# A change to a kernel

A Trainium2 kernel in Tile. Each change is traced through the code before it is run; then its result is given, and at the end why.

## The reference

~~~python
import numpy as np
import jax
import jax.numpy as jnp
def _softmax(x, axis=-1):
    return jax.nn.softmax(x, axis=axis)
def _gelu(x):
    return jax.nn.gelu(x, approximate=True)
def _silu(x):
    return jax.nn.silu(x)
def _sigmoid(x):
    return jax.nn.sigmoid(x)
def _layernorm(x, axis=-1, eps=1e-05):
    m = jnp.mean(x, axis=axis, keepdims=True)
    v = jnp.var(x, axis=axis, keepdims=True)
    return (x - m) / jnp.sqrt(v + eps)
def _scatter_add(tgt, idx, src, axis=0):
    return tgt.at[idx].add(src)
def _segment_sum(src, seg, n):
    return jax.ops.segment_sum(src, seg, n)
kernel_name = 'mk_flamingo_gated_d1_seqx_r4_7792cc'
def setup_inputs(seed: int=0):
    np.random.seed(seed)
    _w = jnp.asarray
    def _rec_inputs():
        import jax
        import jax.numpy as jnp
        _rk = jax.random.key(seed)
        x = -0.0003929 + 0.9999 * jax.random.normal(jax.random.fold_in(_rk, 1), (16, 128, 1024), jnp.float32)
        _lenS = 128 - jax.random.randint(jax.random.fold_in(_rk, 7), (16,), 0, max(1, 128 // 4) + 1, jnp.int32)
        _lenS2 = 128 - jax.random.randint(jax.random.fold_in(_rk, 8), (16,), 0, max(1, 128 // 4) + 1, jnp.int32)
        _ctx_4096P = jax.random.normal(jax.random.fold_in(_rk, 11), (16, 16, 1024), jnp.float32)
        _ctx_4096c = jax.random.dirichlet(jax.random.fold_in(_rk, 511), 0.3 * jnp.ones((16,), jnp.float32), (16, 128))
        _ctx_4096t = jnp.einsum('bsk,bkd->bsd', _ctx_4096c, _ctx_4096P)
        _ctx_4096t = _ctx_4096t * jax.lax.rsqrt(jnp.mean(jnp.square(_ctx_4096t)) + 1e-12) * 0.953939
        ctx_4096 = 2.81802e-05 + 1.00001 * (_ctx_4096t + 0.3 * jax.random.normal(jax.random.fold_in(_rk, 611), (16, 128, 1024), jnp.float32))
        _g = jax.random.normal(jax.random.fold_in(_rk, 9001), (2, 1), jnp.float32)
        _g = jnp.sign(_g) * jnp.maximum(jnp.abs(_g), 1.0) + (_g == 0) * 1.0
        g_xattn = _g[0]
        g_ffn = _g[1]
        return (x, ctx_4096, g_xattn, g_ffn)
    x, ctx_4096, g_xattn, g_ffn = _rec_inputs()
    def _L0_xattn_setup():
        import jax, jax.numpy as jnp
        import numpy as np
        EMBED = 1024
        HEADS = 32
        GROUP = 4
        KV_HEADS = HEADS // GROUP
        HEAD_DIM = EMBED // HEADS
        B, S = (2, 512)
        key = jax.random.key(seed)
        ks = jax.random.split(key, 7)
        scale = 0.02
        return {'queries': jax.random.normal(ks[0], (B, S, EMBED), dtype=jnp.float32), 'keys': jax.random.normal(ks[1], (B, S, EMBED), dtype=jnp.float32), 'values': jax.random.normal(ks[2], (B, S, EMBED), dtype=jnp.float32), 'Wq': jax.random.normal(ks[3], (EMBED, EMBED), dtype=jnp.float32) * scale, 'Wk': jax.random.normal(ks[4], (EMBED, KV_HEADS * HEAD_DIM), dtype=jnp.float32) * scale, 'Wv': jax.random.normal(ks[5], (EMBED, KV_HEADS * HEAD_DIM), dtype=jnp.float32) * scale, 'Wo': jax.random.normal(ks[6], (EMBED, EMBED), dtype=jnp.float32) * scale}
    _L0_xattn_all = _L0_xattn_setup()
    _L0_xattn_in = {k: v for k, v in _L0_xattn_all.items() if k in ('Wq', 'Wk', 'Wv', 'Wo')}
    del _L0_xattn_all
    def _L0_ffn_setup():
        import jax, jax.numpy as jnp
        import numpy as np
        D = 1024
        F = 2752
        B, S = (4, 512)
        key = jax.random.key(seed)
        k_x, k_g, k_u, k_d = jax.random.split(key, 4)
        scale = 0.02
        return {'x': jax.random.normal(k_x, (B, S, D), dtype=jnp.float32), 'W_gate': jax.random.normal(k_g, (F, D), dtype=jnp.float32) * scale, 'W_up': jax.random.normal(k_u, (F, D), dtype=jnp.float32) * scale, 'W_down': jax.random.normal(k_d, (D, F), dtype=jnp.float32) * scale}
    _L0_ffn_all = _L0_ffn_setup()
    _L0_ffn_in = {k: v for k, v in _L0_ffn_all.items() if k in ('W_gate', 'W_up', 'W_down')}
    del _L0_ffn_all
    return {'x': x, 'ctx_4096': ctx_4096, 'g_xattn': g_xattn, 'g_ffn': g_ffn, 'L0_xattn_Wq': _L0_xattn_in['Wq'], 'L0_xattn_Wk': _L0_xattn_in['Wk'], 'L0_xattn_Wv': _L0_xattn_in['Wv'], 'L0_xattn_Wo': _L0_xattn_in['Wo'], 'L0_ffn_W_gate': _L0_ffn_in['W_gate'], 'L0_ffn_W_up': _L0_ffn_in['W_up'], 'L0_ffn_W_down': _L0_ffn_in['W_down']}
def reference(x, ctx_4096, g_xattn, g_ffn, L0_xattn_Wq, L0_xattn_Wk, L0_xattn_Wv, L0_xattn_Wo, L0_ffn_W_gate, L0_ffn_W_up, L0_ffn_W_down):
    import jax
    import jax.numpy as jnp
    def _L0_xattn_ref(queries, keys, values, Wq, Wk, Wv, Wo):
        import jax, jax.numpy as jnp
        import numpy as np
        EMBED = 1024
        HEADS = 32
        GROUP = 4
        KV_HEADS = HEADS // GROUP
        HEAD_DIM = EMBED // HEADS
        B, S = (2, 512)
        b, s, _ = queries.shape
        q = (queries @ Wq).reshape(b, s, KV_HEADS, GROUP, HEAD_DIM)
        k = (keys @ Wk).reshape(b, s, KV_HEADS, HEAD_DIM)
        v = (values @ Wv).reshape(b, s, KV_HEADS, HEAD_DIM)
        scale = 1.0 / jnp.sqrt(jnp.asarray(HEAD_DIM, dtype=q.dtype))
        scores = jnp.einsum('bqhgd,bkhd->bhgqk', q, k) * scale
        attn = jax.nn.softmax(scores, axis=-1)
        out = jnp.einsum('bhgqk,bkhd->bqhgd', attn, v)
        out = out.reshape(b, s, EMBED)
        return out @ Wo
    def _L0_ffn_ref(x, W_gate, W_up, W_down):
        import jax, jax.numpy as jnp
        import numpy as np
        D = 1024
        F = 2752
        B, S = (4, 512)
        out_shape = x.shape[:-1] + (W_down.shape[0],)
        xt = x.reshape(-1, x.shape[-1])
        up = xt @ W_up.T
        gate = jax.nn.silu(xt @ W_gate.T)
        y = gate * up @ W_down.T
        return y.reshape(out_shape)
    x = x + jnp.tanh(g_xattn[0]) * _L0_xattn_ref(_layernorm(x, axis=-1), ctx_4096, ctx_4096, L0_xattn_Wq, L0_xattn_Wk, L0_xattn_Wv, L0_xattn_Wo)
    x = x + jnp.tanh(g_ffn[0]) * _L0_ffn_ref(_layernorm(x, axis=-1), L0_ffn_W_gate, L0_ffn_W_up, L0_ffn_W_down)
    return x
_drawn_inputs = setup_inputs
def setup_inputs(seed=0):
    import zlib
    import numpy as np
    out = dict(_drawn_inputs(seed))
    spreads = {}
    factors = {}
    for name, (base, spread) in spreads.items():
        noise = np.random.default_rng([zlib.crc32(name.encode()), seed]).standard_normal(out[name].shape)
        drawn = base * np.exp(spread * noise) if base else spread * noise
        out[name] = jnp.asarray(drawn.astype(out[name].dtype))
    for name, factor in factors.items():
        out[name] = (out[name] * factor).astype(out[name].dtype)
    return out
~~~

## The kernel

This version passes the check below.

~~~python
import math
from contextlib import ExitStack
import concourse.bass as bass
import concourse.tile as tile
from concourse import bass_isa, mybir
from concourse._compat import with_exitstack
from concourse.bass import ts
from concourse.masks import make_identity
F32 = mybir.dt.float32
F32R = mybir.dt.float32r
AF = mybir.ActivationFunctionType
ALU = mybir.AluOpType
PSUM = bass.MemoryType.PSUM
DRAM = bass.MemoryType.DRAM
P = 128
NTOK = 2048
D = 1024
KT = D // P
FF = 2752
NFT = 22
KV = 8
G = 4
HD = 32
TB = 512
ONES = 16
VW = 2 * HD + ONES
NBLK = NTOK // TB
BPB = TB // P
EPS = 1e-5
SCALE = 1.0 / math.sqrt(HD)
KQ = KT // 2
NGRP = NTOK // (2 * TB)
CHUNKS = (range(0, 8), range(8, 16), range(16, 22))
BANK = {1: "x", 2: "y", 3: "z", 4: "x", 5: "z", 6: "x", 7: "x"}
ORDER = (1, 5, 6, 2, 7, 3, 4)
QUARTERS = ("m6", "m7", "m3", "m4")
MOST, REST, ALL = slice(0, TB // 2), slice(TB // 2, TB), slice(0, TB)
FIRST = ((1, ALL), (2, ALL), (6, MOST), (5, MOST), (7, MOST), (5, REST), (6, REST), (7, REST), (3, ALL), (4, ALL))
LEAD = 27
RATE = 1.08
@with_exitstack
def flamingo_kernel(ctx: ExitStack, tc: tile.TileContext, x, ctxt, gx, gf, wqkv, wo, wgu, wd, out):
    nc = tc.nc
    def pool(name, side=None, space=None):
        kw = {"name": name, "bufs": 1}
        if side:
            kw["side"] = side
        if space:
            kw["space"] = space
        return tc.tile_pool(**kw)
    cst = ctx.enter_context(pool("cst", "left"))
    dr = ctx.enter_context(pool("dr", None, DRAM))
    mA = ctx.enter_context(pool("mA", "right"))
    fx = ctx.enter_context(pool("fx", "right"))
    ident = cst.tile([P, P], F32, name="ident")
    make_identity(nc, ident)
    mhalf = cst.tile([P, 1], F32, name="mhalf")
    nc.gpsimd.memset(mhalf, -0.5)
    gate = cst.tile([P, 2], F32, name="gate")
    nc.scalar.dma_start(gate[:, 0:1], gx.partition_broadcast(P))
    nc.scalar.dma_start(gate[:, 1:2], gf.partition_broadcast(P))
    tg = cst.tile([P, 3], F32, name="tg")
    def gates():
        nc.scalar.activation(tg[:, 0:2], gate, AF.Tanh)
        nc.vector.tensor_scalar(tg[:, 2:3], tg[:, 1:2], -1.0, None, ALU.mult)
    qd, kd, vd = ([None] * NBLK for _ in range(3))
    for t in range(NBLK):
        qd[t] = dr.tile([KV // 2, 2, HD, 2 * G, TB], F32, name=f"qd{t}")
        kd[t] = dr.tile([3, HD, KV, TB], F32, name=f"kd{t}")
        vd[t] = dr.tile([TB, KV * VW], F32, name=f"vd{t}")
    od, rd, x1d = ([None] * (NTOK // P) for _ in range(3))
    for b in range(NTOK // P):
        od[b] = dr.tile([KV // 2, VW, 2, G, P], F32, name=f"od{b}")
        rd[b] = dr.tile([KV // 2, 2, G, P], F32, name=f"rd{b}")
        x1d[b] = dr.tile([P, D], F32, name=f"x1d{b}")
    hd = [[dr.tile([BPB, P, len(c), 2 * P], F32, name=f"hd{i}{g}") for g in range(NGRP)] for i, c in enumerate(CHUNKS)]
    def f32(a):
        return a.bitcast(F32)
    def split(h, l, src):
        nc.scalar.copy(h, src)
        nc.vector.tensor_tensor(l, src, f32(h), ALU.subtract)
    def mm3(ps, lh, ll, rh, rl, first, last):
        nc.tensor.matmul(ps, lh, rh, start=first, stop=False)
        nc.tensor.matmul(ps, lh, rl, start=False, stop=False)
        nc.tensor.matmul(ps, ll, rh, start=False, stop=last)
    def moments(st, i, half):
        if st is None:
            st = cst.tile([P, 2, 6], F32, name="bst", tag="bst", bufs=2)
        nc.vector.bn_stats(st[:, i, :], half)
        return st
    rs_ = cst.tile([P, NTOK // P], F32, name="rs_")
    nb_ = cst.tile([P, NTOK // P], F32, name="nb_")
    def layernorm(st, b):
        mv = cst.tile([P, 2], F32, name="mv", tag="mv", bufs=2)
        nc.vector.bn_aggr(mv, st)
        ve = cst.tile([P, 1], F32, name="ve", tag="ve", bufs=2)
        nc.vector.tensor_scalar(ve, mv[:, 1:2], EPS, None, ALU.add)
        nm = cst.tile([P, 1], F32, name="nm", tag="nm", bufs=2)
        nc.vector.tensor_scalar(nm, mv[:, 0:1], -1.0, None, ALU.mult)
        rs, nb = rs_[:, b : b + 1], nb_[:, b : b + 1]
        nc.gpsimd.tensor_tensor(rs, ve, mhalf, ALU.pow)
        nc.gpsimd.tensor_tensor(nb, nm, rs, ALU.mult)
        return rs, nb
    def projections(pp, early, ps_, quarters, hooks):
        seq = [(g, u) for g in range(NGRP) for u in (8, 9, 10, 11, *range(8))]
        ready, at, raws = [], [0], {}
        def room(g=1):
            if g == 0:
                return early.tile([P, D], F32, name="first", tag="first", bufs=8)
            return pp.tile([P, D], F32, name="raw4", tag="raw4", bufs=4)
        def bank():
            return ps_.tile([P, TB], F32, name="mm", tag="mm", bufs=4)
        def pieces(i):
            return (slice(0, D // 2), slice(D // 2, D)) if i == 0 else (slice(0, D),)
        def wload(i):
            if i < len(seq):
                raws[i] = room()
                for s in pieces(i):
                    nc.sync.dma_start(raws[i][:, s], wqkv[seq[i][1]][:, s])
        def wsplit():
            i = at[0]
            if i < len(seq):
                wh = pp.tile([P, D], F32R, name="wh", tag="wh", bufs=2)
                wl = pp.tile([P, D], F32R, name="wl", tag="wl", bufs=2)
                for s in pieces(i):
                    split(wh[:, s], wl[:, s], raws[i][:, s])
                raws.pop(i)
                ready.append((wh, wl))
                at[0] += 1
                if i >= 3:
                    wload(i + 1)
        ctx_, craws = {}, {}
        def ctx_load(g, i):
            if g < NGRP and i < 2 * KQ:
                a, k = divmod(i, KQ)
                craws[i] = room(g)
                nc.sync.dma_start(
                    craws[i].rearrange("p (k t) -> p k t", k=2),
                    ctxt[ts(k, 2 * P), ts(2 * g + a, TB)].rearrange("(k p) t -> p k t", p=P),
                )
        def ctx_split(g, i):
            if g < NGRP:
                a, k = divmod(i, KQ)
                if k % 2 == 0:
                    n = QUARTERS[2 * a + k // 2]
                    ctx_[g, a, k // 2] = mA.tile([P, 2, KQ, TB], F32R, name=n, tag=n)
                c = ctx_[g, a, k // 2]
                s = slice(2 * (k % 2), 2 * (k % 2) + 2)
                split(c[:, 0, s], c[:, 1, s], craws.pop(i).rearrange("p (k t) -> p k t", k=2))
        xs, xn = {}, {}
        def xn_room():
            e = [
                fx.tile([P, KQ, TB], F32R, name="raw", tag="raw", bufs=2),
                fx.tile([P, KQ, TB], F32R, name="raw", tag="raw", bufs=2),
                fx.tile([P, KQ, TB], F32R, name="sum", tag="sum"),
                fx.tile([P, KQ, TB], F32R, name="sta", tag="sta"),
            ]
            o = [pp.tile([P, KQ, TB], F32R, name=f"xn{i}", tag=f"xn{i}") for i in range(4)]
            return [[z[0:2], z[2:4]] for z in (e, o)]
        def x_load(b, g=0):
            xs[b] = room(g)
            nc.sync.dma_start(xs[b], x[ts(b, P), :])
        def stats(b):
            st = moments(None, 0, xs[b][:, :512])
            layernorm(moments(st, 1, xs[b][:, 512:]), b)
        def normed(b):
            nc.vector.tensor_scalar(xs[b], xs[b], rs_[:, b : b + 1], nb_[:, b : b + 1], ALU.mult, ALU.add)
        def transposed(b):
            x_ = xs.pop(b)
            hl = xn[b // (2 * BPB)][b // BPB % 2]
            for h in range(2):
                pt = bank().rearrange("p (i t) -> p i t", t=P)
                for i in range(4):
                    nc.tensor.transpose(pt[:, i, :], x_[:, ts(4 * h + i, P)], ident)
                split(hl[0][h][:, :, ts(b % BPB, P)], hl[1][h][:, :, ts(b % BPB, P)], pt)
        def evacuate(ps, *dst):
            e = pp.tile([P, 2, TB], F32R, name="e", tag="e", bufs=2)
            split(e[:, 0, :], e[:, 1, :], ps)
            for z in dst:
                src = f32(e[:, : z.shape[0]])
                nc.sync.dma_start(z.rearrange("s d h t -> (d h) s t"), src)
        vt = pp.tile([P, 2, KV, VW], F32R, name="vt")
        one = cst.tile([P, 1], F32, name="one")
        nc.gpsimd.memset(one, 1.0)
        for i in range(2):
            nc.gpsimd.tensor_copy(vt[:, i, :, HD : HD + ONES], one.unsqueeze(2).to_broadcast([P, KV, ONES]))
        def wo_load(i):
            z, k = i // 2, 2 * (i % 2)
            r = KQ * (z % 2) + k
            craws[i] = room()
            nc.sync.dma_start(
                craws[i].rearrange("p (k t) -> p k t", k=2), wo[r : r + 2, :, ts(z // 2, TB)].rearrange("k p d -> p k d")
            )
        def wo_split(i):
            z, k = i // 2, 2 * (i % 2)
            n = QUARTERS[z]
            if k == 0:
                quarters[n] = mA.tile([P, 2, KQ, TB], F32R, name=n, tag=n)
            m = quarters[n]
            split(m[:, 0, k : k + 2], m[:, 1, k : k + 2], craws.pop(i).rearrange("p (k t) -> p k t", k=2))
        todo = {}
        def at_step(g, q, *fns):
            todo.setdefault((g, q), []).extend(fns)
        def step(g, q):
            for fn in todo.pop((g, q), []):
                fn()
        n = 2 * BPB
        QS = 16
        T0 = (11, 12, 13, 14, 16, 17, 18, 19)
        for g in range(NGRP):
            for q in (0, 6, 8, 14, 16, 22, 24, 30, 32, 38, 40, 46):
                at_step(g, q, wsplit)
            for i in range(n):
                b = g * n + i
                if g == 0:
                    q = T0[i]
                    at_step(0, q - 1, lambda b=b: normed(b))
                    at_step(0, q, lambda b=b: transposed(b), lambda b=b: x_load(n + b))
                    at_step(0, QS + 3 + i, lambda b=b: (stats(n + b), xs.pop(n + b)))
                else:
                    q = 2 * i + 2
                    at_step(1, q - 2, lambda b=b: normed(b))
                    at_step(1, q, lambda b=b: transposed(b))
                    if i + 3 < n:
                        at_step(1, q, lambda b=b: x_load(b + 3, 1))
            if g == 0:
                at_step(0, 5, gates)
                for i in range(n):
                    at_step(0, T0[i] - 3, lambda i=i: stats(i))
                for i in range(n):
                    at_step(0, QS + 11 + 2 * i, lambda i=i: ctx_load(1, i))
                    at_step(0, QS + 14 + 2 * i if i < n - 1 else QS + 27, lambda i=i: ctx_split(1, i))
                for i in range(3):
                    at_step(0, QS + 29 + i, lambda b=n + i: x_load(b, 1))
            else:
                for i in range(n):
                    at_step(1, QS - 2 + 2 * i, lambda i=i: wo_load(i))
                    at_step(1, QS + 1 + 2 * i, lambda i=i: wo_split(i))
                for q, fns in hooks.items():
                    at_step(1, QS + q, *fns)
        wload(0)
        for i in range(KQ):
            ctx_load(0, i)
        wload(1)
        for i in range(KQ, n):
            ctx_load(0, i)
        wload(2)
        wload(3)
        wsplit()
        for i in range(KQ):
            ctx_split(0, i)
        for b in range(KQ):
            x_load(b)
        for i in range(KQ, n):
            at_step(0, i - KQ + 1, lambda i=i: ctx_split(0, i), lambda i=i: x_load(i))
        for g in range(NGRP):
            xn[g] = xn_room()
            q = 0
            wk = []
            for a in range(2):
                for f in range(2):
                    if a == 0:
                        wk.append(ready.pop(0))
                    wh, wl = wk[f]
                    ps = bank()
                    for k in range(KT):
                        if k % 4 == 0:
                            step(g, q)
                            q += 1
                        c = ctx_[g, a, k // 4]
                        mm3(
                            ps, wh[:, ts(k, P)], wl[:, ts(k, P)], c[:, 0, k % 4], c[:, 1, k % 4], k == 0, k == KT - 1
                        )
                        if k == 3:
                            yield
                    z = kd[2 * g + a][:, ts(f, HD // 2)]
                    evacuate(ps, z[1:3], z[0:1])
                    yield
            wv = []
            for a in range(2):
                acc = [bank() for _ in range(2)]
                acc = [acc[b // 2][:, ts(b % 2, 256)] for b in range(BPB)]
                for h in range(2):
                    if a == 0:
                        wv.append(ready.pop(0))
                    wh, wl = wv[h]
                    c = ctx_[g, a, h]
                    for b in range(BPB):
                        if b % 2 == 0:
                            step(g, q)
                            q += 1
                        for k in range(KQ):
                            s = ts(k, 256)
                            mm3(
                                acc[b], c[:, 0, k, ts(b, P)], c[:, 1, k, ts(b, P)], wh[:, s], wl[:, s],
                                h == k == b % 2 == 0, h == 1 and k == KQ - 1 and b % 2 == 1,
                            )
                        if b % 2:
                            if h == 1:
                                for i in range(2):
                                    pv = acc[b - 1 + i].rearrange("p (h d) -> p h d", d=HD)
                                    split(vt[:, i, :, HD + ONES :], vt[:, i, :, :HD], pv)
                                nc.sync.dma_start(
                                    vd[2 * g + a][ts(b // 2, 2 * P), :].rearrange("(i p) c -> p i c", p=P),
                                    f32(vt).rearrange("p i h d -> p i (h d)"),
                                )
                            yield
            use = {}
            order = [(f + d, a) for f in (0, 2, 4, 6) for a in range(2) for d in range(2)]
            for f, a in order:
                if f not in use:
                    use[f] = ready.pop(0)
                wh, wl = use[f]
                xh, xl = xn[g][a]
                ps = bank()
                for k in range(KT):
                    h, kk = divmod(k, 4)
                    if kk == 0:
                        step(g, q)
                        q += 1
                    mm3(ps, wh[:, ts(k, P)], wl[:, ts(k, P)], xh[h][:, kk], xl[h][:, kk], k == 0, k == KT - 1)
                    if k == 3:
                        yield
                evacuate(ps, qd[2 * g + a][f // 2, :, ts(f % 2, HD // 2)])
                yield
    def attention(ap, ps_, cells, gap, lags, npr, nq, nb):
        units = [(m, j) for m in range(len(cells)) for j in range(2)]
        ks, vs, qs, ss, pr, mx, ph, pl, po = ({} for _ in range(9))
        done = {}
        later = {}
        def load_k(m):
            if m < len(cells):
                t, c, b = cells[m]
                bt = ts(b, P)
                ks[m] = ap.tile([96, 2, P], F32R, name="ks", tag="ks", bufs=2)
                h = slice(2 * c, 2 * c + 2)
                nc.sync.dma_start(f32(ks[m]), kd[t].rearrange("s d h t -> (s d) h t")[:, h, bt])
        def load_v(m):
            if m < len(cells):
                t, c, b = cells[m]
                vs[m] = ap.tile([P, 2, VW], F32R, name="vta", tag="vta", bufs=2)
                nc.sync.dma_start(
                    f32(vs[m]).rearrange("p h d -> p (h d)"), vd[t][ts(b, P), 2 * c * VW : (2 * c + 2) * VW]
                )
        def load_q(m):
            if m < len(cells):
                t, c, b = cells[m]
                qs[m] = ap.tile([96, 2 * G, P], F32R, name="qs", tag="qs", bufs=nq)
                src = qd[t][c, :, :, :, ts(b, P)]
                nc.sync.dma_start(f32(qs[m][: 2 * HD]), src.rearrange("s d h t -> (s d) h t"))
                nc.sync.dma_start(f32(qs[m][2 * HD :]), src[0])
        def scores(n):
            m, j = units[n]
            ss[n] = ps_.tile([P, TB], F32, name="sc", tag="sc", bufs=nb)
            nc.tensor.matmul(ss[n], ks[m][:, j, :], qs[m][:, ts(j, G)], start=True, stop=True)
            if j == 1:
                ks.pop(m)
                load_k(m + 2)
                qs.pop(m)
                load_q(m + nq)
        def take(n):
            pr[n] = ap.tile([P, TB], F32, name="pr", tag="pr", bufs=npr)
            nc.scalar.copy(pr[n], ss.pop(n))
            mx[n] = ap.tile([P, TB], F32, name="mx", tag="mx")
            nc.gpsimd.partition_all_reduce(mx[n], pr[n], P, bass_isa.ReduceOp.max)
        def shift(n):
            nc.vector.tensor_tensor(pr[n], pr[n], mx.pop(n), ALU.subtract)
        def expo(n):
            nc.scalar.activation(pr[n], pr[n], AF.Exp, scale=SCALE)
            ph[n] = ap.tile([P, TB], F32R, name="ph", tag="ph", bufs=2)
            nc.scalar.copy(ph[n], pr[n])
        def rest(n):
            pl[n] = ap.tile([P, TB], F32R, name="pl", tag="pl", bufs=2)
            nc.vector.tensor_tensor(pl[n], pr.pop(n), f32(ph[n]), ALU.subtract)
        def gather(n):
            m, j = units[n]
            po[n] = ps_.tile([P, TB], F32, name="av", tag="av", bufs=nb)
            nc.tensor.matmul(po[n][:VW], vs[m][:, j, :], ph.pop(n), start=True, stop=False)
            nc.tensor.matmul(po[n][:VW], vs[m][:, j, :], pl.pop(n), start=False, stop=True)
            if j == 1:
                vs.pop(m)
                load_v(m + 2)
        def leave(n, i):
            m, j = units[n]
            t, c, b = cells[m]
            os_ = ap.tile([VW, G, P], F32, name="os", tag="os", bufs=nb)
            copy = nc.vector.tensor_copy if gap == 1 and n % 2 else nc.scalar.copy
            copy(os_.rearrange("p g t -> p (g t)"), po.pop(n)[:VW])
            bb, k = t * BPB + b, 2 * c + j
            nc.sync.dma_start(od[bb][k % 4, :, k // 4], os_)
            done[bb] = done.get(bb, 0) + 1
            if done[bb] == KV:
                rc = ap.tile([P, 32], F32, name="rc", tag="rc", bufs=2)
                def fetch():
                    nc.sync.dma_start(rc, od[bb][:, HD].rearrange("k z g (r x) -> k (z g r) x", x=32))
                def invert():
                    nc.vector.reciprocal(rc, rc)
                    nc.sync.dma_start(rd[bb].rearrange("k z g (r x) -> (k z g r) x", x=32), rc)
                later.setdefault(i + gap, []).append(fetch)
                later.setdefault(i + 4 * gap, []).append(invert)
        for m in range(2):
            load_k(m)
            load_q(m)
        for m in range(2):
            load_v(m)
        for m in range(2, nq):
            load_q(m)
        for _ in range(4):
            yield
        n_units = len(units)
        steps = dict(zip((scores, take, shift, expo, rest, gather, leave), lags))
        order = (gather, scores, take, shift, expo, rest, leave) if gap == 1 else (rest, shift, scores, take, gather, leave, expo)
        last = (n_units - 1) * gap + max(lags)
        i = 0
        while i <= last or later:
            for fn in later.pop(i, []):
                fn()
            for fn in order:
                n = i - steps[fn]
                if n >= 0 and n % gap == 0 and n // gap < n_units:
                    n //= gap
                    if fn is leave:
                        leave(n, i)
                    else:
                        fn(n)
            yield
            i += 1
    fp = mB = psB = None
    def stile(i):
        n = "abc"[i]
        return (fx if i == 0 else fp).tile([P, 2, 2, KQ, P], F32R, name=f"st{n}", tag=f"st{n}")
    class Outer:
        def __init__(self, g):
            self.g = g
            self.raw, self.rr, self.o, self.xr, self.st = ({} for _ in range(5))
        def load(self, i):
            if i >= 2 * BPB:
                return
            b = self.g * 2 * BPB + i
            raw = fx.tile([P, 2, KV, P], F32, name="raw", tag="raw", bufs=2)
            for i_, d in enumerate((slice(HD + ONES, VW), slice(0, HD))):
                src = od[b][:, d].rearrange("k d z g t -> k d (z g t)")
                nc.sync.dma_start(raw[:, i_].rearrange("p h t -> p (h t)"), src)
            rr = fx.tile([P, 2, KV, P], F32, name="sum", tag="sum")[:, 0]
            row = rd[b].rearrange("k z g t -> k (z g t)").unsqueeze(1).to_broadcast([KV // 2, HD, KV * P])
            nc.sync.dma_start(rr.rearrange("p h t -> p (h t)"), row)
            self.raw[i], self.rr[i] = raw, rr
        def rows(self, i):
            if i >= 2 * BPB:
                return
            b = self.g * 2 * BPB + i
            self.xr[i] = []
            for j in range(2):
                c = fp.tile([P, TB], F32, name="c", tag="c", bufs=5)
                nc.sync.dma_start(c, x[ts(b, P), ts(j, TB)])
                self.xr[i].append(c)
        def norm(self, i):
            raw = self.raw[i]
            nc.vector.tensor_tensor(raw[:, 0], raw[:, 0], raw[:, 1], ALU.add)
            nc.vector.tensor_tensor(raw[:, 0], raw[:, 0], self.rr.pop(i), ALU.mult)
        def part(self, i):
            raw = self.raw.pop(i)
            o = stile((i + 1) % 3 if i else 0)
            split(o[:, 0].rearrange("p h k t -> p (h k) t"), o[:, 1].rearrange("p h k t -> p (h k) t"), raw[:, 0])
            self.o[i] = o
        def product(self, i, cb, j, before=(None, None)):
            o = self.o[i]
            ps = psB.tile([P, TB], F32, name=f"b{'xz'[j]}", tag=f"b{'xz'[j]}", bufs=2)
            for h in range(2):
                if before[h]:
                    before[h]()
                w = cb[QUARTERS[2 * j + h]]
                for k in range(KQ):
                    mm3(ps, o[:, 0, h, k], o[:, 1, h, k], w[:, 0, k], w[:, 1, k], h == k == 0, h == 1 and k == KQ - 1)
            s = self.xr[i][j]
            nc.vector.scalar_tensor_tensor(s, ps, tg[:, 0:1], s, ALU.mult, ALU.add)
            b = self.g * 2 * BPB + i
            nc.sync.dma_start(x1d[b][:, ts(j, TB)], s)
            self.st[i] = moments(self.st.get(i), j, s)
        def second(self, i, meanwhile=None):
            rs, nb = layernorm(self.st.pop(i), self.g * 2 * BPB + i)
            z = fp.tile([P, 2, TB], F32, name="std", tag="std")
            if meanwhile:
                meanwhile()
            for j in range(2):
                nc.scalar.activation(z[:, j], self.xr[i][j], AF.Identity, bias=nb, scale=rs)
            self.xr[i] = z
        def transposed(self, i, mq):
            z = self.xr.pop(i)
            for q in range(2):
                pt = psB.tile([P, 4, P], F32, name=f"b{'yz'[q]}", tag=f"b{'yz'[q]}", bufs=2)
                for k in range(4):
                    nc.tensor.transpose(pt[:, k, :], z[:, q, ts(k, P)], ident)
                nc.scalar.copy(mq[q, i // BPB][:, :, ts(i % BPB, P)], pt)
    def still(raw, n, eng):
        sb = {}
        a = [[raw[:, i, j] for j in range(2)] for i in range(2)]
        s_ = fx.tile([P, 4, KQ, P], F32, name="sum", tag="sum")
        s1, s2, s3, s4 = (s_[:, i, :n] for i in (1, 0, 2, 3))
        sub, tt = ALU.subtract, eng.tensor_tensor
        def pair(i, names, src):
            k = len(names)
            c = stile(i) if i < 3 else fp.tile([P, 2, 1, KQ, P], F32R, name="std", tag="std")
            split(c[:, 0, :k, :n], c[:, 1, :k, :n], src)
            for i, name in enumerate(names):
                sb[name] = c[:, :, i]
        def first():
            tt(s1, a[1][0], a[1][1], sub)
            tt(s2, s1, a[0][0], sub)
            pair(0, (1, 2), raw[:, 0])
        def second():
            tt(s3, a[0][0], a[1][0], sub)
            tt(s4, a[0][1], s2, ALU.add)
            pair(1, (6, 5), s_[:, 0:2, :n])
        def third():
            pair(2, (7, 3), s_[:, 2:4, :n])
        def fourth():
            pair(3, (4,), raw[:, 1, 1:2])
        return sb, [first, second, third, fourth]
    def product(ps, st, mv, n, start, cols):
        for k in range(n):
            lh, ll, rh, rl = st[:, 0, k], st[:, 1, k], mv[:, 0, k, cols], mv[:, 1, k, cols]
            for i, (l_, r_) in enumerate(((lh, rh), (lh, rl), (ll, rh))):
                nc.tensor.matmul(
                    ps, l_, r_, start=start and k == i == 0, stop=k == n - 1 and i == 2, skip_group_check=not start
                )
    def mtile(name):
        return (mA if name in QUARTERS else mB).tile([P, 2, KQ, TB], F32R, name=name, tag=name)
    class Gated:
        def __init__(self, g, f):
            self.g, self.f, self.n = g, f, KQ
            self.after, self.before = {}, []
        def load(self):
            self.raw = fx.tile([P, 2, 2, KQ, P], F32, name="raw", tag="raw", bufs=2)
            nc.sync.dma_start(self.raw.rearrange("p m h k f -> p m (h k f)"), wgu[self.f].rearrange("m p c -> p m c"))
        def sums(self):
            busy = self.g == 0 or self.f < 2
            return still(self.raw, KQ, nc.vector if busy else nc.gpsimd)
        def begin(self):
            self.c = {}
        def room(self, i):
            self.c[i] = fp.tile([P, TB], F32, name="c", tag="c", bufs=5)
            return self.c[i]
        def store(self, src, half):
            c, i = next((c, self.f - r[0]) for c, r in enumerate(CHUNKS) if self.f in r)
            dst = hd[c][self.g][2 * half : 2 * half + 2, :, i].rearrange("b p t -> p b t")
            nc.sync.dma_start(dst, src.rearrange("p (b t) -> p b t", b=2))
        def done(self, p, ps, cols):
            c = self.c
            tt = nc.vector.tensor_tensor
            if p in (1, 5, 6):
                i = {1: 1, 5: 3, 6: 2}[p]
                if cols in (ALL, MOST):
                    self.room(i)
                nc.scalar.copy(c[i][:, cols], ps)
            elif p == 2:
                tt(c[1], ps, c[1], ALU.add)
            elif p == 7:
                tt(c[3][:, cols], c[3][:, cols], ps, ALU.subtract)
            elif p == 3:
                tt(c[2], ps, c[2], ALU.subtract)
                nc.scalar.activation(c[1], c[1], AF.Silu)
                nc.scalar.activation(c[2], c[2], AF.Silu)
                tt(c[2], c[2], c[3], ALU.mult)
                self.store(c[2], 1)
            else:
                tt(c[1], ps, c[1], ALU.mult)
                self.store(c[1], 0)
    class Down:
        PLACE = {1: (0, 0), 2: (0, 0), 5: (1, 1), 6: (0, 1), 7: (1, 1), 3: (0, 1), 4: (1, 0)}
        FIRST, LAST = (1, 5, 6, 4), (2, 7, 3, 4)
        MINUS = (6, 7)
        def __init__(self, c, p):
            self.c, self.p, self.n = c, p, len(CHUNKS[c]) // 2
            self.after, self.before = {}, []
            self.y = {}
        def load(self):
            self.raw = fx.tile([P, 2 * self.n, 2 * P], F32, name="raw", tag="raw", bufs=2)
            nc.sync.dma_start(self.raw, hd[self.c][self.p // BPB][self.p % BPB])
        def sums(self):
            near = self.p < 2
            return still(
                self.raw.rearrange("p (h k) (m t) -> p m h k t", h=2, m=2), self.n, nc.vector if near else nc.gpsimd
            )
        def row(self, p):
            m, j = self.PLACE[p]
            return 2 * self.p + m, ts(j, TB)
        def fetch(self, p):
            b, cols = self.row(p)
            self.y[self.PLACE[p]] = y = fp.tile([P, TB], F32, name="c", tag="c", bufs=5)
            nc.scalar.dma_start(y, x1d[b][:, cols])
        def begin(self):
            pass
        def done(self, p, ps, _):
            y = self.y[self.PLACE[p]]
            g = tg[:, 2:3] if p in self.MINUS else tg[:, 1:2]
            nc.vector.scalar_tensor_tensor(y, ps, g, y, ALU.mult, ALU.add)
            if p in self.LAST:
                b, cols = self.row(p)
                nc.sync.dma_start(out[ts(b, P), cols] if self.c == len(CHUNKS) - 1 else x1d[b][:, cols], y)
    def run(units, cb, ready, steps):
        fetches = [(u, p) for u in units for p in ORDER if isinstance(u, Down) and p in Down.FIRST]
        slot = {(id(u), p): 7 * i + k for i, u in enumerate(units) for k, p in enumerate(ORDER)}
        for i, u in enumerate(units):
            for fn in u.before:
                fn()
            sb, own = ready, steps
            nxt = units[i + 1] if i + 1 < len(units) else None
            ready, steps = nxt.sums() if nxt else (None, [])
            if i + 2 < len(units):
                units[i + 2].load()
            u.begin()
            bank = {}
            for k, (p, cols) in enumerate(FIRST if i == 0 else [(p, ALL) for p in ORDER]):
                z = BANK[p]
                while fetches and slot[id(fetches[0][0]), fetches[0][1]] <= 7 * i + k + 2:
                    v, q = fetches.pop(0)
                    v.fetch(q)
                fresh = z not in bank
                if fresh:
                    bank[z] = psB.tile([P, TB], F32, name=f"b{z}", tag=f"b{z}", bufs=2)
                product(bank[z][:, cols], sb[p], cb[f"m{p}"], u.n, fresh, cols)
                u.done(p, bank[z][:, cols], cols)
                for fn in u.after.get(k if i == 0 else p, []):
                    fn()
                if own:
                    own.pop(0)()
                elif k in ((4, 7, 8, 9) if i == 0 else (3, 4, 5, 6)) and steps:
                    steps.pop(0)()
                yield
        run.left = ready, steps
    def casts(cb, n):
        def cast(name, src, k=slice(0, KQ), cols=slice(0, TB)):
            if name not in cb or cb[name] is None:
                cb[name] = mtile(name)
            c = cb[name]
            kk = slice(k.start, min(k.stop, n))
            split(c[:, 0, kk, cols], c[:, 1, kk, cols], src[:, kk, cols])
        return cast
    def quarter(mq, i, dtype=F32):
        n = f"q{i // 2}{i % 2}"
        return mq.tile([P, KQ, TB], dtype, name=n, tag=n)
    def premake(units, mq, n, src, made):
        a = []
        def start():
            a.append(quarter(mq, 0))
            nc.sync.dma_start(a[0][:, :n], src(0, 0))
        def add(h, j):
            nc.gpsimd.dma_start(a[0][:, :n], src(h, j), accum_op=ALU.add)
        def keep(name, i, j):
            h, l = quarter(mq, i, F32R), quarter(mq, j, F32R)
            split(h[:, :n], l[:, :n], a[0][:, :n])
            made[name] = dr.tile([P, 2, n, TB], F32, name=name + "d", tag=f"{name}d{made['c']}")
            for k, z in enumerate((h, l)):
                nc.sync.dma_start(made[name][:, k], f32(z[:, :n]))
        units[0].before.append(start)
        units[1].before.append(lambda: add(0, 1))
        units[2].before.append(lambda: add(1, 1))
        units[3].after[1] = [lambda: keep("m6", 1, 2)]
        units[4].before.append(lambda: add(1, 0))
        units[5].after[1] = [lambda: keep("m4", 3, 1)]
    def swap(cb, units, mq, n, src, made):
        q = {}
        def load(i, h, j):
            q[i] = quarter(mq, i)
            nc.sync.dma_start(q[i][:, :n], src(h, j))
        def prefetch():
            load(0, 0, 0)
            load(1, 0, 0)
            load(2, 1, 0)
            load(3, 0, 1)
        def add():
            nc.gpsimd.dma_start(q[1][:, :n], src(0, 1), accum_op=ALU.add)
            nc.gpsimd.dma_start(q[3][:, :n], src(1, 1), accum_op=ALU.add)
        def make(name, i):
            cb[name] = None
            casts(cb, n)(name, q[i])
        def bring(name):
            m = cb[name] = mtile(name)
            nc.sync.dma_start(f32(m[:, :, :n]), made[name])
        units[-3].before.append(prefetch)
        units[-2].before.append(add)
        u = units[-1]
        u.after[1] = [lambda: (make("m1", 0), load(0, 1, 1))]
        u.after[5] = [lambda: make("m5", 1)]
        u.after[6] = [lambda: bring("m6")]
        u.after[2] = [lambda: make("m2", 2)]
        u.after[7] = [lambda: make("m7", 3)]
        u.after[3] = [lambda: make("m3", 0)]
        u.after[4] = [lambda: bring("m4")]
    def outer(g, cb, mq, o, units):
        cast = casts(cb, KQ)
        n = 2 * BPB
        q = {}
        def sums(i):
            cols = slice((i % BPB) * P, (i % BPB + 1) * P)
            if i < BPB:
                cast("m1", q[0, 0], cols=cols)
                cast("m2", q[1, 0], cols=cols)
                return
            a, b, c, d = (q[h, j][:, :, cols] for h, j in ((0, 0), (1, 0), (0, 1), (1, 1)))
            add(a, c)
            if i == n - 1:
                cast("m5", q[0, 0], cols=REST)
            add(c, d)
            if i < n - 2:
                cast("m5", q[0, 0], cols=cols)
                add(a, d)
                add(b, a)
        def add(x_, y):
            nc.vector.tensor_tensor(x_, x_, y, ALU.add)
        four = {"m6": (0, 0), "m7": (0, 1), "m3": (1, 1), "m4": (1, 0)}
        def late(name, cols):
            if cols is not REST:
                cb[name] = None
            cast(name, q[four[name]], cols=cols)
        def last(h, j):
            return q[h, j][:, :, REST]
        o.norm(1)
        o.part(1)
        o.load(2)
        for i in range(n):
            if i + 1 < n:
                o.rows(i + 1)
            if i == n - 2:
                ready, steps = units[0].sums()
            if i >= n - 2:
                steps.pop(0)()
            o.product(i, cb, 0)
            if i == 0:
                pool_ = mq()
                for h in range(2):
                    for j in range(2):
                        q[h, j] = pool_.tile([P, KQ, TB], F32, name=f"q{h}{j}", tag=f"q{h}{j}")
                o.product(i, cb, 1)
            elif i < n - 1:
                o.product(i, cb, 1, (None, lambda: o.transposed(i - 1, q)))
            else:
                o.product(i, cb, 1, (lambda: late("m6", MOST), lambda: o.transposed(i - 1, q)))
            if i < n - 1:
                o.second(i)
                if i + 2 < n:
                    o.norm(i + 2)
                    o.part(i + 2)
                if i:
                    sums(i - 1)
                if i + 3 < n:
                    o.load(i + 3)
                else:
                    units[i + 3 - n].load()
            else:
                o.second(i, lambda: (sums(i - 1), late("m7", MOST)))
        after = units[0].after
        after[1] = [lambda: (o.transposed(n - 1, q), sums(n - 1))]
        after[3] = [lambda: (add(last(0, 0), last(1, 1)), late("m6", REST))]
        after[4] = [lambda: (late("m7", REST), add(last(1, 0), last(0, 0)))]
        after[5] = [lambda: late("m3", ALL)]
        after[6] = [lambda: late("m4", ALL)]
        yield from run(units, cb, ready, steps)
    with ExitStack() as body:
        body.enter_context(tc.manual_schedule())
        cb = {}
        o = Outer(0)
        hooks = {
            26: [lambda: o.load(0)],
            29: [lambda: o.norm(0), lambda: o.part(0), lambda: o.load(1)],
        }
        with pool("pp", "right") as pp, pool("psP", None, PSUM) as psP:
            pairs = [(t, b) for t in range(2) for b in range(BPB)]
            cells = [(t, c, b) for c in range(2) for t, b in pairs] + [(t, c, b) for t, b in pairs for c in range(2, 4)]
            with pool("early", "left") as early:
                host = projections(pp, early, psP, cb, hooks)
                for _ in range(LEAD):
                    next(host)
            with pool("att", "left") as att:
                follow = attention(att, psP, cells, 1, (0, 1, 2, 3, 4, 5, 5), 4, 2, 2)
                due = 0
                for _ in host:
                    due += RATE
                    while due >= 1:
                        next(follow, None)
                        due -= 1
                for _ in follow:
                    pass
        mB = body.enter_context(pool("mB", "right"))
        fp = body.enter_context(pool("fp", "right"))
        psB = body.enter_context(pool("psB", None, PSUM))
        groups = [[Gated(g, f) for f in range(NFT)] for g in range(NGRP)]
        downs = [[Down(c, p) for p in range(NTOK // (2 * P))] for c in range(len(CHUNKS))]
        tail = groups[1] + sum(downs, [])
        for a, b in zip(tail, tail[1:]):
            a.follow = b
        with pool("mq", "left") as mq:
            o.rows(0)
            host = outer(0, cb, lambda: mq, o, groups[0])
            for _ in range(7):
                next(host)
        o = Outer(1)
        with pool("att", "left") as att, pool("psC", None, PSUM) as psC:
            cells = [(t, c, b) for t in (2, 3) for b in range(BPB) for c in range(KV // 2)]
            follow = attention(att, psC, cells, 2, (0, 0, 1, 2, 3, 5, 5), 4, 2, 1)
            for _ in range(len(FIRST) + 7 * (NFT - 3) + 3 - 7):
                next(follow, None)
                next(host)
            for _ in follow:
                pass
        mq = body.enter_context(pool("mq", "left"))
        w = {}
        def fill(z):
            w[z] = quarter(mq, z)
            src = wo[KQ * (z % 2) : KQ * (z % 2) + KQ, :, ts(z // 2, TB)]
            nc.sync.dma_start(w[z], src.rearrange("k p d -> p k d"))
        def turn(z):
            cb[QUARTERS[z]] = None
            casts(cb, KQ)(QUARTERS[z], w[z])
        for z in range(4):
            fill(z)
        u = groups[0][-1]
        u.before.append(lambda: (o.rows(0), o.load(0)))
        u.after[5] = [lambda: o.norm(0)]
        u.after[6] = [lambda: turn(0)]
        u.after[2] = [lambda: (o.part(0), o.load(1))]
        u.after[7] = [lambda: turn(1)]
        u.after[3] = [lambda: turn(2)]
        u.after[4] = [lambda: turn(3)]
        for _ in host:
            pass
        for name in ("m1", "m2", "m5"):
            cb[name] = None
        def part(c):
            def src(h, j):
                n = len(CHUNKS[c]) // 2
                r = CHUNKS[c][0] * P + h * n * P
                return wd[r : r + n * P, ts(j, TB)].rearrange("(k p) d -> p k d", p=P)
            return src
        before = (groups[1], *downs)
        for c in range(len(CHUNKS)):
            n, made = len(CHUNKS[c]) // 2, {"c": c}
            premake(groups[1][1 + 6 * c :], mq, n, part(c), made)
            swap(cb, before[c], mq, n, part(c), made)
        for _ in outer(1, cb, lambda: mq, o, tail):
            pass
def kernel(**inputs):
    import numpy as np
    import concourse.bacc as bacc
    from concourse.bass_utils import run_bass_kernel_spmd as run
    c = np.ascontiguousarray
    w = {k[3:]: np.asarray(v) for k, v in inputs.items() if k.startswith("L0_")}
    def units(a):
        return c(a.reshape(KT, P, -1, P).transpose(2, 1, 0, 3).reshape(-1, P, D))
    def heads(a):
        return c(a.reshape(D, -1, 8, HD).transpose(0, 1, 3, 2).reshape(D, -1))
    def padded(a):
        return np.concatenate([a, np.zeros((NFT * P - FF, D), np.float32)])
    gu = np.stack([units(c(padded(w[k]).T)) for k in ("ffn_W_gate", "ffn_W_up")], axis=1)
    wv = w["xattn_Wv"].reshape(2, 4, P, 256).transpose(0, 2, 1, 3).reshape(2, P, D)
    arrays = {
        "in_x": c(np.asarray(inputs["x"]).reshape(NTOK, D)),
        "in_ctxt": c(np.asarray(inputs["ctx_4096"]).reshape(NTOK, D).T),
        "in_gx": c(np.asarray(inputs["g_xattn"]).reshape(1)),
        "in_gf": c(np.asarray(inputs["g_ffn"]).reshape(1)),
        "in_wqkv": np.concatenate([units(heads(w["xattn_Wq"])), units(heads(w["xattn_Wk"])), wv]),
        "in_wo": c(w["xattn_Wo"].reshape(2, KV // 2, G, HD, D).transpose(0, 2, 1, 3, 4).reshape(KV, P, D)),
        "in_wgu": gu,
        "in_wd": padded(c(w["ffn_W_down"].T)),
    }
    nc = bacc.Bacc("TRN2", target_bir_lowering=False, num_devices=1)
    args = [nc.dram_tensor(k, a.shape, mybir.dt.from_np(a.dtype), kind="ExternalInput").ap() for k, a in arrays.items()]
    args.append(nc.dram_tensor("out_x", (NTOK, D), F32, kind="ExternalOutput").ap())
    with tile.TileContext(nc, schedule_with_timeline_sim=True) as tc:
        flamingo_kernel(tc, *args)
    r = run(nc, [arrays], core_ids=[0])
    return r.results[0]["out_x"].reshape(16, P, D)
~~~

## The check

Each version is built for the chip and then run in the instruction-level simulator with its race detector on. The run must end, and the outputs must be finite and agree with the reference within bounds. A version can fail by a data race, a semaphore race, a deadlock, NaN or inf, wrong values, a read of memory that it has not written, or a refusal by the build. The simulator fills memory that was never written with NaN and refuses most reads of bytes that still belong to an earlier tile. Tile gives a tile its slot at its first write; tiles of one tag take their slots in the order in which the code first writes them, while other ready work may be reordered; a deadlock over slots is found when the kernel is built.

## Change 1, to the kernel above

~~~diff
--- before.py
+++ after.py
@@ -173,12 +173,17 @@
                 for i in range(4):
                     nc.tensor.transpose(pt[:, i, :], x_[:, ts(4 * h + i, P)], ident)
                 split(hl[0][h][:, :, ts(b % BPB, P)], hl[1][h][:, :, ts(b % BPB, P)], pt)
+        stores = []
+        def flush():
+            while stores:
+                stores.pop(0)()
         def evacuate(ps, *dst):
             e = pp.tile([P, 2, TB], F32R, name="e", tag="e", bufs=2)
             split(e[:, 0, :], e[:, 1, :], ps)
-            for z in dst:
-                src = f32(e[:, : z.shape[0]])
-                nc.sync.dma_start(z.rearrange("s d h t -> (d h) s t"), src)
+            def store():
+                for z in dst:
+                    nc.sync.dma_start(z.rearrange("s d h t -> (d h) s t"), f32(e[:, : z.shape[0]]))
+            stores.append(store)
         vt = pp.tile([P, 2, KV, VW], F32R, name="vt")
         one = cst.tile([P, 1], F32, name="one")
         nc.gpsimd.memset(one, 1.0)
@@ -204,6 +209,7 @@
         def step(g, q):
             for fn in todo.pop((g, q), []):
                 fn()
+            flush()
         n = 2 * BPB
         QS = 16
         T0 = (11, 12, 13, 14, 16, 17, 18, 19)
@@ -300,10 +306,9 @@
                                 for i in range(2):
                                     pv = acc[b - 1 + i].rearrange("p (h d) -> p h d", d=HD)
                                     split(vt[:, i, :, HD + ONES :], vt[:, i, :, :HD], pv)
-                                nc.sync.dma_start(
-                                    vd[2 * g + a][ts(b // 2, 2 * P), :].rearrange("(i p) c -> p i c", p=P),
-                                    f32(vt).rearrange("p i h d -> p i (h d)"),
-                                )
+                                dst = vd[2 * g + a][ts(b // 2, 2 * P), :].rearrange("(i p) c -> p i c", p=P)
+                                src = f32(vt).rearrange("p i h d -> p i (h d)")
+                                stores.append(lambda dst=dst, src=src: nc.sync.dma_start(dst, src))
                             yield
             use = {}
             order = [(f + d, a) for f in (0, 2, 4, 6) for a in range(2) for d in range(2)]
@@ -387,7 +392,7 @@
             copy = nc.vector.tensor_copy if gap == 1 and n % 2 else nc.scalar.copy
             copy(os_.rearrange("p g t -> p (g t)"), po.pop(n)[:VW])
             bb, k = t * BPB + b, 2 * c + j
-            nc.sync.dma_start(od[bb][k % 4, :, k // 4], os_)
+            later.setdefault(i + 1, []).append(lambda: nc.sync.dma_start(od[bb][k % 4, :, k // 4], os_))
             done[bb] = done.get(bb, 0) + 1
             if done[bb] == KV:
                 rc = ap.tile([P, 32], F32, name="rc", tag="rc", bufs=2)
@@ -395,9 +400,10 @@
                     nc.sync.dma_start(rc, od[bb][:, HD].rearrange("k z g (r x) -> k (z g r) x", x=32))
                 def invert():
                     nc.vector.reciprocal(rc, rc)
+                def keep():
                     nc.sync.dma_start(rd[bb].rearrange("k z g (r x) -> (k z g r) x", x=32), rc)
-                later.setdefault(i + gap, []).append(fetch)
-                later.setdefault(i + 4 * gap, []).append(invert)
+                for k_, fn in enumerate((fetch, invert, keep)):
+                    later.setdefault(i + 3 + 3 * k_ if gap == 1 else i + 2 + 2 * k_, []).append(fn)
         for m in range(2):
             load_k(m)
             load_q(m)
~~~

### Trace

1. The hunks, in order.
   - Hunk 1: adds `stores` and `flush()`. `evacuate` still fills `e` (tag "e", bufs=2), but its DMAs into `kd`/`qd` become a closure appended to `stores`.
   - Hunk 2: `step(g, q)` calls `flush()` after its todo functions.
   - Hunk 3: the `vt` to `vd` DMA is appended to `stores`, with `dst` and `src` bound as defaults.
   - Hunk 4: in `leave`, the `os_` to `od[bb]` DMA moves to `later[i + 1]`.
   - Hunk 5: `invert` is split into `invert` and `keep`. The offsets are 3, 6, 9 for gap 1 and 2, 4, 6 for gap 2.

2. Closures in `evacuate`. Does `store` see a later `e` or `dst`? Both are locals of one call, so each closure keeps its own. The slice `e[:, : z.shape[0]]` and the rearrangement are unchanged. For K, `z[1:3]` gives 2 and `z[0:1]` gives 1. Binding is sound.

3. Rotation of `e`. Each unit calls `step` at k == 0 and k == 4. Unit j's store is therefore emitted at the first step of unit j+1, before unit j+1's `evacuate` writes an `e`. At most one closure is pending, so two slots suffice.

4. The single `vt`. With h == 1, b = 1 writes `vt` and appends. At b = 2, `step` flushes, and b = 3 then rewrites `vt`. The DMA precedes the overwrite in program order, so the write-after-read edge is recorded. The append at b = 3 is flushed at the next a's b = 0. After a = 1 it is flushed by the first Q unit. Nothing is overwritten early.

5. Do attention loads come before their delayed stores in program order? Host yields per g are 8 for K, 8 for V and 32 for Q. Q unit j yields at 17+2j and 18+2j. LEAD = 27 stops inside j = 5. Units j = 0..3 (c = 0, both t) have been flushed by the start of j = 4. `load_q(8)` (c = 1, t = 0) runs at `scores` n = 9, the 14th `next(follow)`, near host yield 40. Its last store (j = 5) is emitted just after yield 28. For c = 3, t = 0, `load_q(17)` runs near yield 57 against a store after yield 44. For c = 3, t = 1, the store left over from g = 0 is flushed by `step(1, 0)`, just after yield 48, and its load comes later still. Group 0 is complete before use.

6. Who flushes the last store of group 1? The unit list is `[(f + d, a) for f in (0, 2, 4, 6) for a in range(2) for d in range(2)]`. First trips: (0,0), (1,0), (0,1), (1,1). Middle, j = 8: (4,0). Last, j = 15: (7,1). The steps for j = 15 at g = 1 are q = 46 and q = 47:
   - q = 46 flushes the store of (6,1).
   - q = 47 finds `stores` empty.
   - Then `evacuate(ps, qd[2 * g + a][f // 2, :, ts(f % 2, HD // 2)])` appends a store to `qd[3][3, :, 16:32]`, and `yield` follows.
   - On resumption the `for f, a in order` loop ends, and so does `for g in range(NGRP)`. The generator returns.
   
   `flush` is called only from `step`, and nothing after the loop calls either one. The driver runs `for _ in host` to exhaustion and then drains `follow`; it has no handle on `stores`. This closure is never executed.

7. Does anything else write those bytes? `qd[3]` is a DRAM tile of shape [4, 2, 32, 8, 512], written only through `evacuate`. Unit (6,1) writes d = 0..15 of c = 3. Rows d = 16..31 for both s, all 8 h and all 512 tokens have no writer.

8. Who reads them? The second attention has `cells = [(t, c, b) for t in (2, 3) for b in range(BPB) for c in range(KV // 2)]`. Cell m = 19 is (3, 3, 0), and 23, 27, 31 follow with the same t and c. `load_q(19)` reads `qd[t][c, :, :, :, ts(b, P)]` as (s d), so partitions 16–31 and 48–63 of `qs` come from unwritten DRAM. The second DMA, `src[0]`, puts more of it at partitions 80–95. It is issued after `scores` of m = 17, on every schedule. The following matmul contracts over all 96 partitions and would carry NaN into every score of that cell.

9. Attention's deferred `od` store. In `leave`, `i`, `bb`, `k` and `os_` are call locals, and the new loop variable is `k_`, so `k` is not rebound.
   - Gap 1, bufs=2: the store at i+1 runs before the next leave.
   - Gap 2, bufs=1: the store at i+1 precedes the leave at i+2.
   - The last `od` store at i+1 precedes `fetch` at i+3 or i+2.
   - `while i <= last or later` drains all entries.

10. The `rc` tag, bufs=2. In the later part of gap 1, blocks finish every 4 steps. Each is live from i+3 to i+9. The third starts at i+11, after the first's `keep`. With gap 2, blocks finish 8 units (16 steps) apart. No slot cycle arises.

11. Is `rd[0]` stored before `o.load(0)`? That hook is at (1, 42), after host yield 90, by when about 68 follow steps have run. Block 0 ends with unit n = 35, leaving at i = 40. `keep` at i = 49 is the 54th step. Block 1's `keep` is the 58th, before the hook at (1, 45). Ordered.

12. Weighing. Binding, slots and timing of the delayed stores all hold, except for the final Q store of group 1, which stays in the list. The reader in step 8 meets never-written DRAM with certainty. NaN in the scores would be the consequence of that read, and no earlier fault was found. The forecast is a read of unwritten memory at `load_q` for t = 3, c = 3.

Verdict before the run: it reads memory that it has not written, or goes out of bounds (chance of passing: 3 in 100).

### Result

The version produced NaN or inf.

~~~text
NonfiniteError: qd3_86 has 32768 nan elements, 50%
~~~

## Trying a fix

Step 6 found it: the last Q unit (7,1) of g = 1 leaves its store in `stores`. `qd3_86` is `qd[3]`; `load_q` reads 64 x 1024 = 65536 elements per cell, and the missing `ts(1, HD // 2)` rows are 32 x 1024 = 32768, the 50% reported.

~~~diff
--- before.py
+++ after.py
@@ -329,4 +329,5 @@
                 evacuate(ps, qd[2 * g + a][f // 2, :, ts(f % 2, HD // 2)])
                 yield
+        flush()
     def attention(ap, ps_, cells, gap, lags, npr, nq, nb):
         units = [(m, j) for m in range(len(cells)) for j in range(2)]
~~~

The driver exhausts `host`, so the added `flush()` runs after the last `yield`, while `pp` is open and `e` is live, and before the second `attention` issues any `load_q`. One closure is pending, so no `e` slot is overrun and no space is added. The `vd` stores are already flushed by later steps, and `later` is drained by its own loop. The remaining risk is a second fault in the delayed `od` or `rd` stores; their order recounts as sound. Chance of passing: 93 in 100.

The patched version passed the check.

The run confirms that one `flush()` after the `g` loop suffices in the simulator; the patched version was not run on a chip. The patch cures the fault and takes back no deferral: the last store is still issued after the `yield` that follows its append. "`load_q` reads 64 x 1024 = 65536 elements per cell" counts its first DMA alone; the second, from `src[0]`, reads 32768 more. The deferrals passed together; no run tested a hunk alone.

## Why change 1 failed

The rule that decides the case is in the code: a closure put in `stores` runs only if a later `flush()` follows its append. Before the change `evacuate` issued its DMAs itself, so the end of the generator needed no flush. A chip would be harmed too: the program holds no store for those rows, and the scores would use whatever DRAM contained. Not run on a chip.

The trace in hindsight. Steps 6 to 8 decided it. Step 12 and the verdict name the failure as a read of unwritten memory, and the run reported it as NaN elements, so the cause was right and the kind of report was not.

Step 5 is false in numbers. It says "`load_q(8)` (c = 1, t = 0) runs at `scores` n = 9, the 14th `next(follow)`, near host yield 40". The call passes `nq` = 2, so the load follows m = 6, which is n = 13, the 18th `next(follow)`, near yield 44. It also says "`load_q(17)` runs near yield 57". That load follows m = 15, n = 31, the 36th `next(follow)`, near yield 61. Both true values widen the margin, so its conclusion stands.

The patched version keeps the deferrals examined in steps 2 to 5 and 9 to 11, and it passed with them.

To carry over. When stores are moved into a list that a later loop step flushes, follow the last iteration of the last loop and check that some flush runs after its append, before the stored data are read and before the source is rewritten. The flush may stand in the generator or in its caller.
